# A change to a kernel

A Trainium2 kernel in raw Bass. Each change is traced through the code before it is run; then its result is given, and at the end why.

## The inputs

The reference program's inputs, by name, type and shape:

~~~text
x: float32 [128, 32, 512]
cond_512: float32 [128, 64]
L0_cond_weights: float32 [4, 32, 32, 3]
L0_cond_biases: float32 [4, 32]
L0_cond_mod_w: float32 [4, 32, 64]
L0_cond_mod_b: float32 [4, 32]
L0_ffn_W: float32 [512, 512]
L0_ffn_bias: float32 [512]
L0_ffn_A: float32 [16, 16, 512]
L0_ffn_Bf: float32 [16, 512, 16]
L0_ffn_coeffs: float32 [16]
L0_ffn_scales: float32 [16]
L1_cond_weights: float32 [4, 32, 32, 3]
L1_cond_biases: float32 [4, 32]
L1_cond_mod_w: float32 [4, 32, 64]
L1_cond_mod_b: float32 [4, 32]
L1_ffn_W_base: float32 [512, 512]
L1_ffn_b_base: float32 [512]
L1_ffn_W_router: float32 [8, 512]
L1_ffn_lora_A: float32 [8, 16, 512]
L1_ffn_lora_B: float32 [8, 512, 16]
L2_cond_weights: float32 [4, 32, 32, 3]
L2_cond_biases: float32 [4, 32]
L2_cond_mod_w: float32 [4, 32, 64]
L2_cond_mod_b: float32 [4, 32]
L2_ffn_gate: float32 [8, 16]
L2_ffn_kernel: float32 [512, 512]
L2_ffn_bias: float32 [512]
L2_ffn_lora_A: float32 [16, 32, 512]
L2_ffn_lora_B: float32 [16, 512, 32]
L2_ffn_lora_A_shared: float32 [32, 512]
L2_ffn_lora_B_shared: float32 [512, 32]
L3_cond_weights: float32 [4, 32, 32, 3]
L3_cond_biases: float32 [4, 32]
L3_cond_mod_w: float32 [4, 32, 64]
L3_cond_mod_b: float32 [4, 32]
L3_ffn_W_up: float32 [512, 512]
L3_ffn_gate_w: float32 [4, 512]
L3_ffn_expert_bias: float32 [4]
L3_ffn_lora_A: float32 [4, 8, 512]
L3_ffn_lora_B: float32 [4, 512, 8]
~~~

## The kernel

This version passes the check below. Parts that the changes do not touch are left out, as marked.

~~~python
from contextlib import ExitStack
import numpy as np
import concourse.bass as bass
from concourse import mybir
SAMPLES, CH, LEN = 128, 32, 512
LAYERS, CONVS, TAPS, STYLE = 4, 4, 3, 64
P = 128
PH = P // CH
Q = LEN // PH
TILE = PH
TILES = 4
GROUP = TILE * TILES
ITERS = SAMPLES // (2 * GROUP)
PAIR = 2 * GROUP
HALO = Q + 2
E1, R1 = 8, 16
N2, R2 = 16, 32
E3, R3 = 4, 8
SCALE = 1.0 / float(np.sqrt(CH * TAPS ** 2))
EPS = 1e-08
Z1 = E1 * R1 + E1
Z23 = 2 * R2
LORA1_SCALE = 2.0
LOWEST = -3.0e38
F32 = mybir.dt.float32
F32R = mybir.dt.float32r
PASSES = ((0, 0), (0, 1), (1, 0))
ALU = mybir.AluOpType
ACT = mybir.ActivationFunctionType
AX = mybir.AxisListType
HI_A = (0, 1, 2, 3)
HI_B = (5, 4, 7, 6)
LO = (0, 1, 2, 3)
LO_ODD = (1, 0, 3, 2)
PLACED = (
# ... lines 36 to 39 left out
MIXED = (
# ... lines 41 to 45 left out
NP, NM = len(PLACED), len(MIXED)
C0_MID, C0_LEFT, C0_RIGHT = (0, 6), 4, 5
C2_A, C2_B, C2_SIDES = 10, 14, 18
NUP = sum(1 for b in MIXED if b[0] == 1)
UP_A, UP_B, UP_LEFT, UP_RIGHT = 0, 4, 8, 10
DN = NUP
UP_ODD = NM
T_A, T_B, T_S, T_DA, T_DB = 0, 512, 896, 1024, 1152
T_COLS = 1280
# ... lines 55 to 57 left out
    for n, (conv, rows, shift, o) in enumerate(blocks):
# ... lines 59 to 72 left out
def blocks_of(nc, eng, queue, keep, cw, coef, conv, lo, hi, tmp, done, base):
# ... lines 74 to 76 left out
    def tap(t):
        return cw[:, :, conv, t].unsqueeze(2).broadcast_to((P, LAYERS, n, CH))
    def factor(t):
        return coef[:, t, lo:hi].unsqueeze(1).unsqueeze(3).broadcast_to((P, LAYERS, n, CH))
    eng.tensor_tensor(out, tap(0), factor(0), ALU.mult).then_inc(done, 1)
    for t in (1, 2):
        eng.tensor_tensor(part, tap(t), factor(t), ALU.mult).then_inc(done, 1)
        queue.wait_ge(done, base + 2 * t)
        eng.tensor_tensor(out, out, part, ALU.add).then_inc(done, 1)
        queue.wait_ge(done, base + 2 * t + 1)
def weights_program(nc, ctx, io, keep, scratch, style):
    def sb(name, shape, dt=F32):
        return ctx.enter_context(nc.sbuf_tensor(name, shape, dt))
    def sem(name):
        return ctx.enter_context(nc.semaphore(name))
# ... lines 92 to 113 left out
    ps = [ctx.enter_context(nc.psum_tensor(f"w_ps{i}", [P, 512], F32)) for i in range(8)]
# ... lines 115 to 132 left out
    S = slice(R2, 2 * R2)
# ... lines 134 to 143 left out
    with nc.Block() as block:
        @block.sync
        def _(sp):
# ... lines 147 to 151 left out
            ):
                sp.dma_start(dst, src).then_inc(loaded[name], 16)
            for l in (1, 2, 3):
                if l == 1:
# ... lines 156 to 170 left out
        @block.scalar
        def _(act):
            a = nc.scalar
            for name, dst, src in (
# ... lines 175 to 177 left out
            ):
                act.dma_start(dst, src).then_inc(loaded[name], 16)
            act.wait_ge(b3_zero, 1)
            act.dma_start(b3[0:E3 * R3], io["b3"]).then_inc(loaded["b3"], 16)
            n = 0
            for dst, src in (
                (keep["ident"][:], io["ident"]), (keep["iota"][:], io["iota"]), (keep["ob"][:], io["ob"]),
                (keep["wp"][:], io["wp"]), (keep["eb3"][:], io["eb3"]), (keep["cb3"][:], io["cb3"]),
            ):
                act.dma_start(dst, src).then_inc(kept, 16)
                n += 1
            for dst, src in ((style["cond_t"][:], io["cond_t"]), (style["mw"][:], io["mw"]),
                             (style["mb"][:], io["mb"]), (style["cb"][:], io["cb"]), (style["wq"][:], io["wq"])):
                act.dma_start(dst, src).then_inc(styles, 16)
            act.wait_ge(zeroed, 2)
            for name, v, pair in small:
                act.wait_ge(loaded[name], 16)
                a.activation(pair[0], v, ACT.Copy).then_inc(small_hi, 1)
            def layer_hi(l):
                act.wait_ge(loaded[f"w{l}"], 16)
                if l == 0:
                    act.wait_ge(w0_ready, PH)
                a.activation(keep["w"][0][:, l], raw[max(l - 1, 0)][:], ACT.Copy).then_inc(w_hi, 1)
            layer_hi(0)
            for p in range(PH):
                act.wait_ge(a2_done, p + 1)
                a.activation(a2eff[0][:, :, p], ps[p][:, 0:256].rearrange("p (b r) -> p b r", r=R2),
                             ACT.Copy).then_inc(a2_hi, 1)
            for h in range(2):
                act.wait_ge(b2_done, h + 1)
                a.activation(b2eff[0][:, h], ps[4 + h][:], ACT.Copy).then_inc(b2_hi, 1)
            for l in (1, 2, 3):
                layer_hi(l)
            act.wait_ge(blocks_dve, 5)
            for g, row in enumerate(LO_ODD):
                a.activation(keep["wm"][CH * g:CH * (g + 1), :, UP_ODD * CH:(UP_ODD + NUP) * CH],
                             keep["wm"][CH * row:CH * (row + 1), :, 0:NUP * CH], ACT.Copy)
            act.wait_ge(kept, 16 * n)
            act.wait_ge(styles, 16 * 5)
        @block.gpsimd
        def _(pool):
            nc.gpsimd.memset(b3[:], 0.0).then_inc(b3_zero, 1)
            for i in range(2):
                nc.gpsimd.memset(keep["b2"][i][:].bitcast(F32), 0.0).then_inc(zeroed, 1)
            pool.wait_ge(loaded["cw"], 16)
            pool.wait_ge(loaded["coef"], 16)
            blocks_of(nc, nc.gpsimd, pool, keep, cw, coef, 1, NUP, NM, tmp_pool, blocks_pool, 0)
        @block.vector
        def _(dve):
# ... lines 227 to 243 left out
            for p in range(PH):
                dve.wait_ge(w0_done, p + 1)
                v.tensor_tensor(raw[0][:, p], ps[p][:], raw[0][:, p], ALU.add).then_inc(w0_ready, 1)
            for k, (name, x, pair) in enumerate(small):
                dve.wait_ge(small_hi, k + 1)
                v.tensor_tensor(pair[1], x, pair[0].bitcast(F32), ALU.subtract).then_inc(small_lo, 1)
            def layer_lo(l):
                dve.wait_ge(w_hi, l + 1)
                v.tensor_tensor(keep["w"][1][:, l], raw[max(l - 1, 0)][:], keep["w"][0][:, l].bitcast(F32),
                                ALU.subtract).then_inc(w_lo, 1)
            layer_lo(0)
            for p in range(PH):
                dve.wait_ge(a2_hi, p + 1)
                v.tensor_tensor(a2eff[1][:, :, p], ps[p][:, 0:256].rearrange("p (b r) -> p b r", r=R2),
                                a2eff[0][:, :, p].bitcast(F32), ALU.subtract).then_inc(a2_lo, 1)
            for h in range(2):
                dve.wait_ge(b2_hi, h + 1)
                v.tensor_tensor(b2eff[1][:, h], ps[4 + h][:], b2eff[0][:, h].bitcast(F32),
                                ALU.subtract).then_inc(b2_lo, 1)
            for l in (1, 2, 3):
                layer_lo(l)
# ... lines 265 to 285 left out
def factors_program(nc, ctx, io, keep, scratch, style):
    def sb(name, shape, dt=F32):
        return ctx.enter_context(nc.sbuf_tensor(name, shape, dt))
    def sem(name):
        return ctx.enter_context(nc.semaphore(name))
    LK = LAYERS * CONVS
# ... lines 292 to 301 left out
    ps = [ctx.enter_context(nc.psum_tensor(f"f_ps{i}", [P, 512], F32)) for i in range(8)]
    style_done, mod_ready, square_ready, var_done, var_ready, root_ready, chain, tab_ready, tab_out = (
        sem(n) for n in ("style_done", "mod_ready", "square_ready", "var_done", "var_ready", "root_ready",
                         "chain", "tab_ready", "tab_out"))
    with nc.Block() as block:
        @block.sync
        def _(sp):
            sp.wait_ge(tab_ready, 1)
            sp.dma_start(scratch["tab"].rearrange("i p c -> p i c"), tab[:]).then_inc(tab_out, 16)
            sp.wait_ge(tab_out, 16)
        @block.scalar
        def _(act):
            a = nc.scalar
            for l in range(LAYERS):
                act.wait_ge(style_done, l + 1)
                for k in range(CONVS):
                    lk = CONVS * l + k
                    a.activation(s_all[:, l, k], ps[l][:, k * P:(k + 1) * P], ACT.Identity,
                                 bias=mb[:, lk:lk + 1]).then_inc(mod_ready, 1)
                act.wait_ge(mod_ready, CONVS * (l + 1))
                a.activation(s_sq[:, l], s_all[0:CH, l], ACT.Square).then_inc(square_ready, 1)
            for l in range(LAYERS):
                act.wait_ge(var_ready, l + 1)
                a.activation(root[:, l], var[:, l], ACT.Sqrt).then_inc(root_ready, 1)
        @block.vector
        def _(dve):
            v = nc.vector
            v.tensor_tensor(wq[:], wq[:], wq[:], ALU.mult).then_inc(sq, 1)
            dve.wait_ge(sq, 1)
            v.tensor_tensor(wsq[:], wq[:, :, 0], wq[:, :, 1], ALU.add).then_inc(sq, 1)
            dve.wait_ge(sq, 2)
            v.tensor_tensor(wsq[:], wsq[:], wq[:, :, 2], ALU.add).then_inc(sq, 1)
            dve.wait_ge(sq, 3)
            for r in range(PH):
                ins = v.tensor_copy(qrep[:, :, r], wsq[:])
            ins.then_inc(sq, 1)
            steps = 0
            def then(ins):
                nonlocal steps
                steps += 1
                ins.then_inc(chain, 1)
                dve.wait_ge(chain, steps)
            for l in range(LAYERS):
                dve.wait_ge(var_done, l + 1)
                v.tensor_scalar(var[:, l], ps[4 + l][:].rearrange("p (k b) -> p k b", k=CONVS),
                                SCALE * SCALE, EPS, ALU.mult, ALU.add).then_inc(var_ready, 1)
            dve.wait_ge(root_ready, LAYERS)
            then(v.reciprocal(demod[:], root[:]))
# ... lines 350 to 354 left out
            def of(x, k):
                return x[:, :, k].rearrange("p l (i b) -> p i l b", i=ITERS)
            def table(at, k=None):
                n = CONVS if at == T_A else CONVS - 1
                if k is None:
                    return tab[:, :, at:at + LAYERS * PAIR].rearrange("p i (l b) -> p i l b", l=LAYERS)
                return tab[:, :, at:at + LAYERS * n * PAIR].rearrange(
                    "p i (l k b) -> p i l k b", l=LAYERS, k=n)[:, :, :, k]
# ... lines 363 to 398 left out
def main_program(nc, ctx, io, keep, scratch):
    def sb(name, shape, dt=F32):
        return ctx.enter_context(nc.sbuf_tensor(name, shape, dt))
    def sem(name):
        sems.append(ctx.enter_context(nc.semaphore(name)))
        return sems[-1]
    sems = []
    x = [sb(f"x{g}", [P, GROUP, Q]) for g in range(2)]
    tab = sb("tab", [P, T_COLS])
    y3 = [sb(f"y3_{u}", [P, TILE, Q]) for u in range(2)]
    y3t = [sb(f"y3t_{part}", [P, PH, GROUP * CH], F32R) for part in ("hi", "lo")]
    out_t = sb("out_t", [P, GROUP, PH, CH])
    z1 = sb("z1", [P, TILES, P])
    z23 = sb("z23", [P, TILES, P])
    zt = [sb(f"zt_{part}", [P, GROUP * CH], F32R) for part in ("hi", "lo")]
    lg = sb("lg", [P, TILES, 8])
    r_a = sb("r_a", [P, TILES, 8])
    r_b = sb("r_b", [P, TILES, 8])
    oh = sb("oh", [P, TILES, 8])
    oh2 = sb("oh2", [P, TILES, 8])
    ex = sb("ex", [P, TILES, 8])
    m1 = sb("m1", [P, TILES])
    m2 = sb("m2", [P, TILES])
# ... lines 422 to 425 left out
    y1 = [sb(f"y1_{u}", [P, 2, TILE, HALO]) for u in range(2)]
    y2 = [sb(f"y2_{u}", [P, 2, TILE, HALO]) for u in range(2)]
    w, ident = keep["w"], keep["ident"]
    conv_ps = [[ctx.enter_context(nc.psum_tensor(f"conv{u}{h}", [P, TILE, Q], F32)) for h in range(2)]
               for u in range(2)]
    tr_ps = ctx.enter_context(nc.psum_tensor("tr_ps", [P, TILE, PH, CH], F32))
    back_ps = ctx.enter_context(nc.psum_tensor("back_ps", [P, TILE, Q], F32))
    lin_ps = [ctx.enter_context(nc.psum_tensor(f"lin{h}", [P, 512], F32)) for h in range(2)]
    zt_ps = back_ps[:].rearrange("p b q -> p (b q)")
    def z_place(l, t):
        width = Z1 if l == 1 else Z23
        return lin_ps[1 if l == 1 and t == TILES - 1 else 0], (0 if l == 1 and t == TILES - 1 else t * width), width
    x_loaded = [[sem(f"x_loaded{g}{t}") for t in range(TILES)] for g in range(2)]
    tab_loaded = sem("tab_loaded")
    a2_loaded = sem("a2_loaded")
    b2_loaded = sem("b2_loaded")
    stored = sem("stored")
    xs_ready = sem("xs_ready")
    c0_done, up_done, c2_done, dn_done, tr_done = (sem(n) for n in ("c0_done", "up_done", "c2_done", "dn_done", "tr_done"))
    y0_ready, y1a_ready, y1b_ready, y2a_ready, y2b_ready, y3_ready, y3t_ready = (
        sem(n) for n in ("y0_ready", "y1a_ready", "y1b_ready", "y2a_ready", "y2b_ready", "y3_ready", "y3t_ready"))
    lin_done, out_ready, back_done, x_ready = (sem(n) for n in ("lin_done", "out_ready", "back_done", "x_ready"))
    z_done, exp_in, exp_done, z_ready, zt_done, zt_hi, zt_ready, rchain, y3t_hi = (
        sem(n) for n in ("z_done", "exp_in", "exp_done", "z_ready", "zt_done", "zt_hi", "zt_ready", "rchain", "y3t_hi"))
    PHASES = 2 * LAYERS
    def turned_cols(part, t):
        return y3t[part][:, :, P * t:P * (t + 1)].rearrange("q p (b c) -> q p b c", c=CH)
    def before(n, layers):
        return sum(1 for m in range(n) if m // 2 in layers)
    def loop_body(it):
        with nc.Block() as block:
            @block.sync
            def _(sp):
# ... lines 459 to 467 left out
                for g in range(2):
                    n = PHASES - 2 + g
                    for t in range(TILES):
                        sp.wait_ge(x_ready, TILES * n + t + 1)
# ... lines 472 to 478 left out
            def _(pool):
                def scale_x(n, t):
                    l, g = n // 2, n % 2
                    if n:
                        pool.wait_ge(c0_done, TILES * (n - 1) + t + 1)
                    lo = T_S + PAIR * l + GROUP * g + TILE * t
                    nc.gpsimd.tensor_tensor(
                        xs[t][:, :, 1:Q + 1], x[g][:, TILE * t:TILE * (t + 1)],
                        tab[:, lo:lo + TILE].unsqueeze(2).broadcast_to((P, TILE, Q)), ALU.mult).then_inc(xs_ready, 1)
                pool.wait_ge(tab_loaded, 16)
                for g in range(2):
# ... lines 490 to 498 left out
            def _(act):
                a = nc.scalar
                def factors(l, k, n, t, b):
                    col = PAIR * (CONVS * l + k) + GROUP * (n % 2) + TILE * t + b
                    bcol = PAIR * ((CONVS - 1) * l + k) + GROUP * (n % 2) + TILE * t + b
                    return tab[:, T_A + col:T_A + col + 1], tab[:, T_B + bcol:T_B + bcol + 1]
                def half(n, t, k, y, done, ready):
                    act.wait_ge(done, TILES * n + t + 1)
                    for b in range(TILE):
                        s, c = factors(n // 2, k, n, t, b)
                        ins = a.activation(y[t % 2][:, 0, b, 1:Q + 1], conv_ps[t % 2][0][:, b], ACT.Identity,
                                           bias=c, scale=s)
                    ins.then_inc(ready, 1)
                def up(n, t):
                    half(n, t, 1, y1, up_done, y1a_ready)
                def third(n, t):
                    half(n, t, 2, y2, c2_done, y2a_ready)
                def first(n, t):
                    act.wait_ge(c0_done, TILES * n + t + 1)
                    for b in range(TILE):
                        s, c = factors(n // 2, 0, n, t, b)
                        ins = a.activation(y0[t % 2][:, b, 1:Q + 1], conv_ps[t % 2][1][:, b], ACT.Identity,
                                           bias=c, scale=s)
                    ins.then_inc(y0_ready, 1)
                def turned(n, t):
                    act.wait_ge(tr_done, TILES * n + t + 1)
                    a.activation(turned_cols(0, t), tr_ps[:].rearrange("q b p c -> q p b c"), ACT.Copy).then_inc(y3t_hi, 1)
                def adapter(n):
                    if n // 2 == 1:
                        act.wait_ge(exp_in, before(n, (1,)) + 1)
                        a.activation(ex[:], r_a[:], ACT.Exp).then_inc(exp_done, 1)
                def adapter_turned(n):
                    if n // 2:
                        act.wait_ge(zt_done, before(n, (1, 2, 3)) + 1)
                        a.activation(zt[0][:], zt_ps, ACT.Copy).then_inc(zt_hi, 1)
                def linear_out(n):
                    l = n // 2
                    for p in range(PH):
                        act.wait_ge(lin_done, PH * n + p + 1)
                        src = lin_ps[p % 2][:].rearrange("q (b c) -> q b c", c=CH)
                        if l < 3:
                            ins = a.activation(out_t[:, :, p], src, ACT.Identity,
                                               bias=keep["ob"][:, PH * l + p:PH * l + p + 1])
                        else:
                            ins = a.activation(out_t[:, :, p], src, ACT.Copy)
                        ins.then_inc(out_ready, 1)
                act.wait_ge(tab_loaded, 16)
                first(0, 0)
                first(0, 1)
                for n in range(PHASES + 1):
                    m = n - 1
                    for t in range(2):
                        if m >= 0:
                            turned(m, 2 + t)
                        if n < PHASES:
                            up(n, t)
                    if m >= 0:
                        adapter(m)
                    if n < PHASES:
                        third(n, 0)
                        third(n, 1)
                    if m >= 0:
                        adapter_turned(m)
                        linear_out(m)
                    if n < PHASES:
                        first(n, 2)
                        first(n, 3)
                        for t in range(2):
                            turned(n, t)
                            up(n, 2 + t)
                        third(n, 2)
                        third(n, 3)
                    if n < PHASES - 1:
                        first(n + 1, 0)
                        first(n + 1, 1)
            @block.vector
            def _(dve):
                v = nc.vector
                steps = 0
                def then(ins):
                    nonlocal steps
                    steps += 1
                    ins.then_inc(rchain, 1)
                    dve.wait_ge(rchain, steps)
                def evacuate(n, t, k, dst, src, done, ready):
                    l = n // 2
                    dve.wait_ge(done, TILES * n + t + 1)
                    for b in range(TILE):
                        col = PAIR * (CONVS * l + k) + GROUP * (n % 2) + TILE * t + b
                        bcol = PAIR * ((CONVS - 1) * l + k) + GROUP * (n % 2) + TILE * t + b
                        c = tab[:, T_B + bcol:T_B + bcol + 1] if k < 3 else keep["cb3"][:, l:l + 1]
                        ins = v.tensor_scalar(dst[:, b], src[:, b], tab[:, T_A + col:T_A + col + 1], c,
                                              ALU.mult, ALU.add)
                    ins.then_inc(ready, 1)
                def up(n, t):
                    evacuate(n, t, 1, y1[t % 2][:, 1, :, 1:Q + 1], conv_ps[t % 2][1], up_done, y1b_ready)
                def third(n, t):
                    evacuate(n, t, 2, y2[t % 2][:, 1, :, 1:Q + 1], conv_ps[t % 2][1], c2_done, y2b_ready)
                def down(n, t):
                    evacuate(n, t, 3, y3[t % 2][:], conv_ps[t % 2][0], dn_done, y3_ready)
                def residual(n, t):
                    dve.wait_ge(back_done, TILES * n + t + 1)
                    xt = x[n % 2][:, TILE * t:TILE * (t + 1)]
                    v.tensor_tensor(xt, back_ps[:], xt, ALU.add).then_inc(x_ready, 1)
                def turned(n, t):
                    dve.wait_ge(y3t_hi, TILES * n + t + 1)
                    v.tensor_tensor(turned_cols(1, t), tr_ps[:].rearrange("q b p c -> q p b c"),
                                    turned_cols(0, t).bitcast(F32), ALU.subtract).then_inc(y3t_ready, 1)
                def wide(small, e):
                    return small[:].unsqueeze(2).broadcast_to((P, TILES, e))
                def best(scores, e, mask, top):
                    iota = keep["iota"][:, 0:e].unsqueeze(1).broadcast_to((P, TILES, e))
                    then(v.tensor_reduce(top[:], scores, AX.X, ALU.max))
                    then(v.tensor_tensor(r_b[:, :, 0:e], scores, wide(top, e), ALU.is_equal))
                    then(v.tensor_tensor(r_b[:, :, 0:e], r_b[:, :, 0:e], iota, ALU.mult))
                    then(v.tensor_reduce(ix[:], r_b[:, :, 0:e], AX.X, ALU.min))
                    then(v.tensor_tensor(mask[:, :, 0:e], wide(ix, e), iota, ALU.is_equal))
                def gated(n):
                    l = n // 2
                    if l == 0:
                        return
                    dve.wait_ge(z_done, before(n, (1, 2, 3)) + 1)
                    if l == 2:
                        for t in range(TILES):
                            ps, at, width = z_place(l, t)
                            ins = v.tensor_copy(z23[:, t, 0:width], ps[:, at:at + width])
                        ins.then_inc(z_ready, 1)
                        return
                    e, r = (E1, R1) if l == 1 else (E3, R3)
                    for t in range(TILES):
                        ps, at, width = z_place(l, t)
                        src = ps[:, at + e * r:at + e * r + e]
                        if l == 1:
                            ins = v.tensor_copy(lg[:, t], src)
                        else:
                            ins = v.tensor_tensor(lg[:, t, 0:e], src, keep["eb3"][:], ALU.add)
                    then(ins)
                    best(lg[:, :, 0:e], e, oh, m1)
                    if l == 1:
                        v.tensor_tensor(r_a[:], lg[:], wide(m1, e), ALU.subtract).then_inc(exp_in, 1)
                        then(v.scalar_tensor_tensor(out=lg[:], in0=oh[:], scalar=LOWEST, in1=lg[:],
                                                    op0=ALU.mult, op1=ALU.add))
                        best(lg[:], e, oh2, m2)
                        then(v.tensor_tensor(oh[:], oh[:], oh2[:], ALU.add))
                        dve.wait_ge(exp_done, before(n, (1,)) + 1)
                        then(v.tensor_tensor(oh[:], oh[:], ex[:], ALU.mult))
                        then(v.tensor_reduce(den[:], oh[:], AX.X, ALU.add))
                        then(v.reciprocal(den[:], den[:]))
                        then(v.tensor_tensor(oh[:], oh[:], wide(den, e), ALU.mult))
                        then(v.tensor_scalar(oh[:], oh[:], LORA1_SCALE, None, ALU.mult))
                    z = z1 if l == 1 else z23
                    for t in range(TILES):
                        ps, at, width = z_place(l, t)
                        ins = v.tensor_tensor(
                            z[:, t, 0:e * r].rearrange("p (e r) -> p e r", r=r),
                            ps[:, at:at + e * r].rearrange("p (e r) -> p e r", r=r),
                            oh[:, t, 0:e].unsqueeze(2).broadcast_to((P, e, r)), ALU.mult)
                        if l == 3:
                            ins = v.tensor_copy(z23[:, t, e * r:width], ps[:, at + e * r:at + width])
                    ins.then_inc(z_ready, 1)
                def adapter_turned(n):
                    if n // 2:
                        dve.wait_ge(zt_hi, before(n, (1, 2, 3)) + 1)
                        v.tensor_tensor(zt[1][:], zt_ps, zt[0][:].bitcast(F32), ALU.subtract).then_inc(zt_ready, 1)
                dve.wait_ge(tab_loaded, 16)
                for n in range(PHASES + 1):
                    m = n - 1
                    for t in range(2):
                        if m >= 0:
                            turned(m, 2 + t)
                        if n < PHASES:
                            up(n, t)
                    if m >= 0:
                        gated(m)
                    if n < PHASES:
                        third(n, 0)
                        third(n, 1)
                    if m >= 0:
                        adapter_turned(m)
                    if n < PHASES:
                        down(n, 0)
                    if m >= 0:
                        residual(m, 0)
                        residual(m, 1)
                    if n < PHASES:
                        down(n, 1)
                    for t in range(2):
                        if n < PHASES:
                            turned(n, t)
                        if m >= 0:
                            residual(m, 2 + t)
                        if n < PHASES:
                            up(n, 2 + t)
                    if n < PHASES:
                        third(n, 2)
                        third(n, 3)
                        down(n, 2)
                        down(n, 3)
            @block.tensor
            def _(pe):
                def mm(out, weights, l, first_block, blocks, rhs, start, stop):
                    return pe.matmul(out, weights[:, l, first_block * CH:(first_block + blocks) * CH], rhs,
                                     start=start, stop=stop, skip_group_check=True)
# ... lines 702 to 718 left out
                def conv_up(n, t):
                    l, u, tau = n // 2, t % 2, TILES * n + t
                    pe.wait_ge(y0_ready, tau + 1)
                    if tau >= 2:
                        pe.wait_ge(y3_ready, tau - 1)
                    y, at = y0[u], (0, UP_ODD)[u]
                    mm(conv_ps[u][0][:], wm, l, at + UP_A, 4, y[:, :, 1:Q + 1], True, False)
                    mm(conv_ps[u][1][:], wm, l, at + UP_B, 4, y[:, :, 1:Q + 1], True, False)
                    mm(conv_ps[u][0][0:2 * CH], wm, l, at + UP_LEFT, 2, y[:, :, 0:Q], False, True)
                    mm(conv_ps[u][1][2 * CH:P], wm, l, at + UP_RIGHT, 2, y[:, :, 2:Q + 2], False, True).then_inc(up_done, 1)
                def conv2(n, t):
                    l, u, tau = n // 2, t % 2, TILES * n + t
                    pe.wait_ge(y1a_ready, tau + 1)
                    pe.wait_ge(y1b_ready, tau + 1)
                    ya, yb = y1[u][:, 0], y1[u][:, 1]
                    pa, pb = conv_ps[u]
                    at = PAIR * l + GROUP * (n % 2) + TILE * t
                    mm(pa[:], wp, l, C2_A, 4, ya[:, :, 1:Q + 1], True, False)
                    mm(pa[:, :, 0], wp, l, C2_A, 4, tab[:, T_DA + at:T_DA + at + TILE], False, False)
                    mm(pb[:], wp, l, C2_B, 4, yb[:, :, 1:Q + 1], True, False)
                    mm(pb[:, :, Q - 1], wp, l, C2_B, 4, tab[:, T_DB + at:T_DB + at + TILE], False, False)
                    mm(pa[0:CH], wp, l, C2_SIDES, 1, yb[:, :, 0:Q], False, True)
                    mm(pa[3 * CH:P], wp, l, C2_SIDES + 1, 1, yb[:, :, 1:Q + 1], False, True)
                    mm(pb[CH:2 * CH], wp, l, C2_SIDES + 2, 1, ya[:, :, 1:Q + 1], False, True)
                    mm(pb[2 * CH:3 * CH], wp, l, C2_SIDES + 3, 1, ya[:, :, 2:Q + 2], False, True).then_inc(c2_done, 1)
                def conv_down(n, t):
                    l, u, tau = n // 2, t % 2, TILES * n + t
                    pe.wait_ge(y2a_ready, tau + 1)
                    pe.wait_ge(y2b_ready, tau + 1)
                    ya, yb = y2[u][:, 0], y2[u][:, 1]
                    ps = conv_ps[u][0]
                    for o in LO:
                        mm(ps[CH * o:CH * (o + 1)], wm, l, DN + o, 1, ya[:, :, 1:Q + 1] if o < 3 else ya[:, :, 2:Q + 2], True, False)
                    for o in LO:
                        ins = mm(ps[CH * o:CH * (o + 1)], wm, l, DN + 4 + o, 1, yb[:, :, 0:Q] if o == 0 else yb[:, :, 1:Q + 1], False, True)
                    ins.then_inc(dn_done, 1)
                def turn(n, t):
                    tau = TILES * n + t
                    pe.wait_ge(y3_ready, tau + 1)
                    if tau:
                        pe.wait_ge(y3t_ready, tau)
                    for b in range(TILE):
                        ins = pe.transpose(tr_ps[:, b].rearrange("q p c -> q (p c)"), y3[t % 2][:, b], ident[:])
                    ins.then_inc(tr_done, 1)
                def adapter(n):
                    l, g = n // 2, n % 2
                    if l == 0:
                        return
                    pe.wait_ge(y3t_ready, TILES * (n + 1))
                    pe.wait_ge(out_ready, PH * n)
                    if l == 2:
                        pe.wait_ge(a2_loaded, 16 * 4)
                    a_l = (None, keep["a1"], [a[:, g] for a in keep["a2"]], keep["a3"])[l]
                    for t in range(TILES):
                        ps, at, width = z_place(l, t)
                        for p in range(PH):
                            for i, (yi, ai) in enumerate(PASSES):
                                ins = pe.matmul(ps[:, at:at + width], y3t[yi][:, p, P * t:P * (t + 1)], a_l[ai][:, p],
                                                start=(p == 0 and i == 0), stop=(p == PH - 1 and i == 2))
                    ins.then_inc(z_done, 1)
                def adapter_turn(n):
                    l = n // 2
                    if l == 0:
                        return
                    pe.wait_ge(z_ready, before(n, (1, 2, 3)) + 1)
                    pe.wait_ge(x_ready, TILES * n)
                    for t in range(TILES):
                        ins = pe.transpose(zt_ps[:, P * t:P * (t + 1)], (z1 if l == 1 else z23)[:, t], ident[:])
                    ins.then_inc(zt_done, 1)
                def linear(n):
                    l, g = n // 2, n % 2
                    pe.wait_ge(y3t_ready, TILES * (n + 1))
                    if l == 2:
                        pe.wait_ge(b2_loaded, 16 * 4)
                    b_l = (None, keep["b1"], [b[:, g] for b in keep["b2"]], keep["b3"])[l]
                    for p in range(PH):
                        if PH * n + p >= 2:
                            pe.wait_ge(out_ready, PH * n + p - 1)
                        ps = lin_ps[p % 2]
                        for k in range(PH):
                            for i, (wi, yi) in enumerate(PASSES):
                                ins = pe.matmul(ps[:], w[wi][:, l, k, p * Q:(p + 1) * Q], y3t[yi][:, k],
                                                start=(k == 0 and i == 0), stop=(k == PH - 1 and i == 2 and l == 0))
                        if l:
                            if p == 0:
                                pe.wait_ge(zt_ready, before(n, (1, 2, 3)) + 1)
                            for i, (bi, zi) in enumerate(PASSES):
                                ins = pe.matmul(ps[:], b_l[bi][:, p * Q:(p + 1) * Q], zt[zi][:], start=False, stop=(i == 2))
                        ins.then_inc(lin_done, 1)
                def turn_back(n, t):
                    if t == 0:
                        pe.wait_ge(out_ready, PH * (n + 1))
                    if TILES * n + t:
                        pe.wait_ge(x_ready, TILES * n + t)
                    for b in range(TILE):
                        ins = pe.transpose(back_ps[:, b], out_t[:, TILE * t + b].rearrange("q p c -> q (p c)"), ident[:])
                    ins.then_inc(back_done, 1)
                pe.wait_ge(tab_loaded, 16)
                conv0_pair(0, 0)
                for n in range(PHASES + 1):
                    m = n - 1
                    for t in range(2):
                        if m >= 0:
                            turn(m, 2 + t)
                        if n < PHASES:
                            conv_up(n, t)
                    if m >= 0:
                        adapter(m)
                    if n < PHASES:
                        conv2(n, 0)
                        conv2(n, 1)
                    if m >= 0:
                        adapter_turn(m)
                        linear(m)
                    if n < PHASES:
                        conv_down(n, 0)
                    if m >= 0:
                        turn_back(m, 0)
                    if n < PHASES:
                        conv0_pair(n, 2)
                    if m >= 0:
                        turn_back(m, 1)
                    if n < PHASES:
                        conv_down(n, 1)
                    for t in range(2):
                        if n < PHASES:
                            turn(n, t)
                        if m >= 0:
                            turn_back(m, 2 + t)
                        if n < PHASES:
                            conv_up(n, 2 + t)
                    if n < PHASES:
                        conv2(n, 2)
                        conv2(n, 3)
                        conv_down(n, 2)
                    if n < PHASES - 1:
                        conv0_pair(n + 1, 0)
                    if n < PHASES:
                        conv_down(n, 3)
        nums = [s.num for s in sems]
        nc.gpsimd.sem_clear(range(min(nums), max(nums) + 1))
        nc.all_engine_barrier()
    with nc.Block() as block:
        @block.vector
        def _(dve):
            for g in range(2):
                nc.vector.memset(y0[g][:, :, 0:HALO:HALO - 1], 0.0)
                for y in (y1[g], y2[g]):
                    nc.vector.memset(y[:, :, :, 0:HALO:HALO - 1], 0.0)
            for t in range(TILES):
                nc.vector.memset(xs[t][:, :, 0:HALO:HALO - 1], 0.0)
            nc.vector.memset(z23[:], 0.0)
    with nc.Fori(0, ITERS) as it:
        loop_body(it)
def build(nc, io):
    with ExitStack() as ctx:
        def sb(name, shape, dt=F32):
            return ctx.enter_context(nc.sbuf_tensor(name, shape, dt))
        def pair(name, shape):
            return [sb(f"{name}_{part}", shape, F32R) for part in ("hi", "lo")]
        keep = {
            "wp": sb("w_placed", [P, LAYERS, NP * CH]),
            "wm": sb("w_mixed", [P, LAYERS, (NM + NUP) * CH]),
            "w": pair("w_lin", [P, LAYERS, PH, LEN]),
            "ob": sb("ob", [P, 3 * PH]),
            "ident": sb("ident", [P, P]),
            "iota": sb("iota", [P, 8]),
            "a1": pair("a1", [P, PH, Z1]),
            "b1": pair("b1", [P, LEN]),
            "a2": pair("a2_cur", [P, 2, PH, Z23]),
            "b2": pair("b2_cur", [P, 2, LEN]),
            "eb3": sb("eb3", [P, E3]),
            "cb3": sb("cb3", [P, LAYERS]),
            "a3": pair("a3", [P, PH, Z23]),
            "b3": pair("b3", [P, LEN]),
        }
        scratch = {
            "tab": nc.dram_tensor("tab_scratch", [ITERS, P, T_COLS], F32).ap(),
            "a2": nc.dram_tensor("a2_scratch", [2, P, 8, PH, R2], F32).ap(),
            "b2": nc.dram_tensor("b2_scratch", [2, 8, R2, LEN], F32).ap(),
        }
        with ExitStack() as outer:
            lk = LAYERS * CONVS
            style = {name: outer.enter_context(nc.sbuf_tensor(name, shape, F32)) for name, shape in (
                ("cond_t", [STYLE, SAMPLES]), ("mw", [STYLE, lk, P]), ("mb", [P, lk]), ("cb", [P, lk]),
                ("wq", [CH, lk, TAPS, CH]))}
            with ExitStack() as inner:
                weights_program(nc, inner, io, keep, scratch, style)
            with ExitStack() as inner:
                factors_program(nc, inner, io, keep, scratch, style)
        with ExitStack() as inner:
            main_program(nc, inner, io, keep, scratch)
def placed_blocks(cw_in):
    where = block_coefficients(PLACED)
    out = np.zeros((PH, CH, LAYERS, NP, CH), np.float32)
    for g, t, n in zip(*np.nonzero(where)):
        out[g, :, :, n] = cw_in[:, :, PLACED[n][0], t]
    return out.reshape(P, LAYERS, NP * CH)
def host_layout(i):
    c = np.ascontiguousarray
    def cols(a):
        return c(a.reshape(a.shape[:-1] + (Q, PH)).swapaxes(-1, -2).reshape(a.shape))
    def rows(a):
        return c(a.reshape((Q, PH) + a.shape[1:]))
    def rep(a):
        return c(np.tile(a, (PH,) + (1,) * (a.ndim - 1)))
    def every(a):
        return c(np.tile(a[None], (P, 1)))
# ... lines 927 to 941 left out
    return {k: c(a) for k, a in {
        "x": x,
        "cond_t": i["cond_512"].T,
        "mw": np.tile(mod_w.transpose(3, 0, 1, 2).reshape(STYLE, lk, CH), (1, 1, PH)),
# ... lines 946 to 957 left out
        "iota": np.tile(np.arange(8, dtype=np.float32) - 8.0, (P, 1)),
# ... lines 959 to 962 left out
        "delta": np.tile(np.eye(R2, dtype=np.float32), (PH, 1)),
# ... lines 964 to 970 left out
def kernel(**inputs):
    import concourse.bacc as bacc
    from concourse.bass_utils import run_bass_kernel_spmd
    arrays = host_layout({k: np.asarray(v) for k, v in inputs.items()})
    nc = bacc.Bacc("TRN2", target_bir_lowering=False, num_devices=1)
    io = {k: nc.dram_tensor(f"in_{k}", a.shape, mybir.dt.from_np(a.dtype), kind="ExternalInput").ap()
          for k, a in arrays.items()}
    io["out"] = nc.dram_tensor("out_x", arrays["x"].shape, F32, kind="ExternalOutput").ap()
    build(nc, io)
    r = run_bass_kernel_spmd(nc, [{f"in_{k}": a for k, a in arrays.items()}], core_ids=[0])
    y = r.results[0]["out_x"].reshape(2 * ITERS, PH, CH, GROUP, Q)
    return np.ascontiguousarray(y.transpose(0, 3, 2, 4, 1)).reshape(SAMPLES, CH, LEN)
~~~

## The check

Each version is built for the chip and then run in the instruction-level simulator with its race detector on. The run must end, and the outputs must be finite and agree with the reference within bounds. A version can fail by a data race, a semaphore race, a deadlock, NaN or inf, wrong values, a read of memory that it has not written, or a refusal by the build. The simulator fills memory that was never written with NaN and refuses most reads of bytes that still belong to an earlier tile. The race detector takes semaphore waits and drains, with what follows from them, as order. Queue order serves between TensorE's matmuls and transposes, except in the row-tile case below; on another engine it does not order a compute instruction's write after an earlier compute instruction's read, whatever the distance. It also counts as data races, when nothing orders them, two engines on one PSUM bank and 32-partition quadrant, reads included; two matmuls from different row tiles of one tiling mode into one bank and quadrant; and two Pool instructions in which different Q7 cores both read or both write the same 16 partitions, the cores being counted from each operand's start partition. A wait on an engine's compute instruction covers its earlier compute instructions. Most reads of SBUF or PSUM bytes last written under another tensor's name are refused, padding included.

## Change 1, to the kernel above

~~~diff
--- before.py
+++ after.py
@@ -408,8 +408,9 @@
     y3 = [sb(f"y3_{u}", [P, TILE, Q]) for u in range(2)]
     y3t = [sb(f"y3t_{part}", [P, PH, GROUP * CH], F32R) for part in ("hi", "lo")]
     out_t = sb("out_t", [P, GROUP, PH, CH])
-    z1 = sb("z1", [P, TILES, P])
-    z23 = sb("z23", [P, TILES, P])
+    z_raw = sb("z_raw", [P, GROUP * CH])
+    logits = sb("logits", [E1, GROUP * CH])
+    z = sb("z", [P, TILES, P])
     zt = [sb(f"zt_{part}", [P, GROUP * CH], F32R) for part in ("hi", "lo")]
     lg = sb("lg", [P, TILES, 8])
     r_a = sb("r_a", [P, TILES, 8])
@@ -432,9 +433,7 @@
     back_ps = ctx.enter_context(nc.psum_tensor("back_ps", [P, TILE, Q], F32))
     lin_ps = [ctx.enter_context(nc.psum_tensor(f"lin{h}", [P, 512], F32)) for h in range(2)]
     zt_ps = back_ps[:].rearrange("p b q -> p (b q)")
-    def z_place(l, t):
-        width = Z1 if l == 1 else Z23
-        return lin_ps[1 if l == 1 and t == TILES - 1 else 0], (0 if l == 1 and t == TILES - 1 else t * width), width
+    z_ps, logit_ps = lin_ps
     x_loaded = [[sem(f"x_loaded{g}{t}") for t in range(TILES)] for g in range(2)]
     tab_loaded = sem("tab_loaded")
     a2_loaded = sem("a2_loaded")
@@ -445,8 +444,9 @@
     y0_ready, y1a_ready, y1b_ready, y2a_ready, y2b_ready, y3_ready, y3t_ready = (
         sem(n) for n in ("y0_ready", "y1a_ready", "y1b_ready", "y2a_ready", "y2b_ready", "y3_ready", "y3t_ready"))
     lin_done, out_ready, back_done, x_ready = (sem(n) for n in ("lin_done", "out_ready", "back_done", "x_ready"))
-    z_done, exp_in, exp_done, z_ready, zt_done, zt_hi, zt_ready, rchain, y3t_hi = (
-        sem(n) for n in ("z_done", "exp_in", "exp_done", "z_ready", "zt_done", "zt_hi", "zt_ready", "rchain", "y3t_hi"))
+    z_done, z_raw_ready, z_turned, exp_in, exp_done, z_ready, zt_done, zt_hi, zt_ready, rchain, y3t_hi = (
+        sem(n) for n in ("z_done", "z_raw_ready", "z_turned", "exp_in", "exp_done", "z_ready", "zt_done", "zt_hi",
+                         "zt_ready", "rchain", "y3t_hi"))
     PHASES = 2 * LAYERS
     def turned_cols(part, t):
         return y3t[part][:, :, P * t:P * (t + 1)].rearrange("q p (b c) -> q p b c", c=CH)
@@ -524,13 +524,25 @@
                     act.wait_ge(tr_done, TILES * n + t + 1)
                     a.activation(turned_cols(0, t), tr_ps[:].rearrange("q b p c -> q p b c"), ACT.Copy).then_inc(y3t_hi, 1)
                 def adapter(n):
+                    l = n // 2
+                    if l:
+                        act.wait_ge(z_done, before(n, (1, 2, 3)) + 1)
+                    if l == 1:
+                        a.activation(z_raw[:], z_ps[:], ACT.Copy)
+                        a.activation(logits[:], logit_ps[0:E1], ACT.Copy).then_inc(z_raw_ready, 1)
+                    elif l == 2:
+                        a.activation(zt[0][0:Z23], z_ps[0:Z23], ACT.Copy).then_inc(zt_hi, 1)
+                    elif l == 3:
+                        a.activation(z_raw[0:Z23], z_ps[0:Z23], ACT.Copy).then_inc(z_raw_ready, 1)
+                def exponentials(n):
                     if n // 2 == 1:
                         act.wait_ge(exp_in, before(n, (1,)) + 1)
                         a.activation(ex[:], r_a[:], ACT.Exp).then_inc(exp_done, 1)
                 def adapter_turned(n):
-                    if n // 2:
-                        act.wait_ge(zt_done, before(n, (1, 2, 3)) + 1)
-                        a.activation(zt[0][:], zt_ps, ACT.Copy).then_inc(zt_hi, 1)
+                    if n // 2 in (1, 3):
+                        rows = E1 * R1 if n // 2 == 1 else E3 * R3
+                        act.wait_ge(zt_done, before(n, (1, 3)) + 1)
+                        a.activation(zt[0][0:rows], zt_ps[0:rows], ACT.Copy).then_inc(zt_hi, 1)
                 def linear_out(n):
                     l = n // 2
                     for p in range(PH):
@@ -556,6 +568,9 @@
                         adapter(m)
                     if n < PHASES:
                         third(n, 0)
+                    if m >= 0:
+                        exponentials(m)
+                    if n < PHASES:
                         third(n, 1)
                     if m >= 0:
                         adapter_turned(m)
@@ -615,24 +630,16 @@
                     then(v.tensor_tensor(mask[:, :, 0:e], wide(ix, e), iota, ALU.is_equal))
                 def gated(n):
                     l = n // 2
-                    if l == 0:
-                        return
-                    dve.wait_ge(z_done, before(n, (1, 2, 3)) + 1)
-                    if l == 2:
-                        for t in range(TILES):
-                            ps, at, width = z_place(l, t)
-                            ins = v.tensor_copy(z23[:, t, 0:width], ps[:, at:at + width])
-                        ins.then_inc(z_ready, 1)
+                    if l not in (1, 3):
                         return
                     e, r = (E1, R1) if l == 1 else (E3, R3)
-                    for t in range(TILES):
-                        ps, at, width = z_place(l, t)
-                        src = ps[:, at + e * r:at + e * r + e]
-                        if l == 1:
-                            ins = v.tensor_copy(lg[:, t], src)
-                        else:
-                            ins = v.tensor_tensor(lg[:, t, 0:e], src, keep["eb3"][:], ALU.add)
-                    then(ins)
+                    dve.wait_ge(z_turned, before(n, (1, 3)) + 1)
+                    if l == 1:
+                        then(v.tensor_copy(lg[:], logit_ps[:, 0:TILES * E1].rearrange("p (t e) -> p t e", e=E1)))
+                    else:
+                        then(v.tensor_tensor(lg[:, :, 0:e], z_ps[:, 0:TILES * Z23].rearrange("p (t c) -> p t c", c=Z23)
+                                             [:, :, e * r:e * r + e],
+                                             keep["eb3"][:].unsqueeze(1).broadcast_to((P, TILES, e)), ALU.add))
                     best(lg[:, :, 0:e], e, oh, m1)
                     if l == 1:
                         v.tensor_tensor(r_a[:], lg[:], wide(m1, e), ALU.subtract).then_inc(exp_in, 1)
@@ -646,20 +653,21 @@
                         then(v.reciprocal(den[:], den[:]))
                         then(v.tensor_tensor(oh[:], oh[:], wide(den, e), ALU.mult))
                         then(v.tensor_scalar(oh[:], oh[:], LORA1_SCALE, None, ALU.mult))
-                    z = z1 if l == 1 else z23
+                    width = P if l == 1 else Z23
                     for t in range(TILES):
-                        ps, at, width = z_place(l, t)
                         ins = v.tensor_tensor(
                             z[:, t, 0:e * r].rearrange("p (e r) -> p e r", r=r),
-                            ps[:, at:at + e * r].rearrange("p (e r) -> p e r", r=r),
+                            z_ps[:, t * width:t * width + e * r].rearrange("p (e r) -> p e r", r=r),
                             oh[:, t, 0:e].unsqueeze(2).broadcast_to((P, e, r)), ALU.mult)
-                        if l == 3:
-                            ins = v.tensor_copy(z23[:, t, e * r:width], ps[:, at + e * r:at + width])
                     ins.then_inc(z_ready, 1)
-                def adapter_turned(n):
-                    if n // 2:
+                def adapter_turned(n, layers):
+                    l = n // 2
+                    if l in layers:
+                        rows = (0, E1 * R1, Z23, E3 * R3)[l]
+                        src = z_ps if l == 2 else zt_ps
                         dve.wait_ge(zt_hi, before(n, (1, 2, 3)) + 1)
-                        v.tensor_tensor(zt[1][:], zt_ps, zt[0][:].bitcast(F32), ALU.subtract).then_inc(zt_ready, 1)
+                        v.tensor_tensor(zt[1][0:rows], src[0:rows], zt[0][0:rows].bitcast(F32),
+                                        ALU.subtract).then_inc(zt_ready, 1)
                 dve.wait_ge(tab_loaded, 16)
                 for n in range(PHASES + 1):
                     m = n - 1
@@ -669,12 +677,15 @@
                         if n < PHASES:
                             up(n, t)
                     if m >= 0:
+                        adapter_turned(m, (2,))
+                    if n < PHASES:
+                        third(n, 0)
+                    if m >= 0:
                         gated(m)
                     if n < PHASES:
-                        third(n, 0)
                         third(n, 1)
                     if m >= 0:
-                        adapter_turned(m)
+                        adapter_turned(m, (1, 3))
                     if n < PHASES:
                         down(n, 0)
                     if m >= 0:
@@ -769,27 +780,41 @@
                     if l == 2:
                         pe.wait_ge(a2_loaded, 16 * 4)
                     a_l = (None, keep["a1"], [a[:, g] for a in keep["a2"]], keep["a3"])[l]
-                    for t in range(TILES):
-                        ps, at, width = z_place(l, t)
+                    products = [(z_ps, 0, P), (logit_ps, P, E1)] if l == 1 else [(z_ps, 0, Z23)]
+                    for ps, col, rows in products:
                         for p in range(PH):
-                            for i, (yi, ai) in enumerate(PASSES):
-                                ins = pe.matmul(ps[:, at:at + width], y3t[yi][:, p, P * t:P * (t + 1)], a_l[ai][:, p],
+                            for i, (ai, yi) in enumerate(PASSES):
+                                ins = pe.matmul(ps[0:rows], a_l[ai][:, p, col:col + rows], y3t[yi][:, p],
                                                 start=(p == 0 and i == 0), stop=(p == PH - 1 and i == 2))
                     ins.then_inc(z_done, 1)
+                def to_tokens(n):
+                    l = n // 2
+                    if l not in (1, 3):
+                        return
+                    rows = P if l == 1 else Z23
+                    pe.wait_ge(z_raw_ready, before(n, (1, 3)) + 1)
+                    for t in range(TILES):
+                        tokens = slice(P * t, P * (t + 1))
+                        ins = pe.transpose(z_ps[:, rows * t:rows * (t + 1)], z_raw[0:rows, tokens], ident[0:rows, 0:rows])
+                        if l == 1:
+                            ins = pe.transpose(logit_ps[:, E1 * t:E1 * (t + 1)], logits[:, tokens], ident[0:E1, 0:E1])
+                    ins.then_inc(z_turned, 1)
                 def adapter_turn(n):
                     l = n // 2
-                    if l == 0:
+                    if l not in (1, 3):
                         return
-                    pe.wait_ge(z_ready, before(n, (1, 2, 3)) + 1)
+                    rows = E1 * R1 if l == 1 else E3 * R3
+                    pe.wait_ge(z_ready, before(n, (1, 3)) + 1)
                     pe.wait_ge(x_ready, TILES * n)
                     for t in range(TILES):
-                        ins = pe.transpose(zt_ps[:, P * t:P * (t + 1)], (z1 if l == 1 else z23)[:, t], ident[:])
+                        ins = pe.transpose(zt_ps[0:rows, P * t:P * (t + 1)], z[:, t, 0:rows], ident[:])
                     ins.then_inc(zt_done, 1)
                 def linear(n):
                     l, g = n // 2, n % 2
                     pe.wait_ge(y3t_ready, TILES * (n + 1))
                     if l == 2:
                         pe.wait_ge(b2_loaded, 16 * 4)
+                        pe.wait_ge(zt_ready, before(n, (1, 2, 3)) + 1)
                     b_l = (None, keep["b1"], [b[:, g] for b in keep["b2"]], keep["b3"])[l]
                     for p in range(PH):
                         if PH * n + p >= 2:
@@ -800,7 +825,7 @@
                                 ins = pe.matmul(ps[:], w[wi][:, l, k, p * Q:(p + 1) * Q], y3t[yi][:, k],
                                                 start=(k == 0 and i == 0), stop=(k == PH - 1 and i == 2 and l == 0))
                         if l:
-                            if p == 0:
+                            if p == 0 and l != 2:
                                 pe.wait_ge(zt_ready, before(n, (1, 2, 3)) + 1)
                             for i, (bi, zi) in enumerate(PASSES):
                                 ins = pe.matmul(ps[:], b_l[bi][:, p * Q:(p + 1) * Q], zt[zi][:], start=False, stop=(i == 2))
@@ -826,6 +851,9 @@
                         adapter(m)
                     if n < PHASES:
                         conv2(n, 0)
+                    if m >= 0:
+                        to_tokens(m)
+                    if n < PHASES:
                         conv2(n, 1)
                     if m >= 0:
                         adapter_turn(m)
@@ -867,7 +895,6 @@
                     nc.vector.memset(y[:, :, :, 0:HALO:HALO - 1], 0.0)
             for t in range(TILES):
                 nc.vector.memset(xs[t][:, :, 0:HALO:HALO - 1], 0.0)
-            nc.vector.memset(z23[:], 0.0)
     with nc.Fori(0, ITERS) as it:
         loop_body(it)
 def build(nc, io):
~~~

### Trace

1. The diff, hunk by hunk.
   - SBUF: `z1` and `z23` go. `z_raw [128,512]`, `logits [8,512]` and `z [128,4,128]` come in, all F32.
   - PSUM names: `z_place` goes, and `z_ps, logit_ps = lin_ps`.
   - Semaphores: `z_raw_ready` and `z_turned` are added.
   - ACT: `adapter` copies PSUM to `z_raw`, `logits` or `zt[0]`; `exponentials` is split off and sits between the two `third` calls; `adapter_turned` covers layers 1 and 3.
   - DVE: `gated` takes layers 1 and 3, waits on `z_turned` and moves after `third(n, 0)`; `adapter_turned` is called twice.
   - PE: adapter products have swapped operands; `to_tokens` is new; `adapter_turn` skips layer 2; `linear` waits earlier for layer 2.
   - The `z23` memset goes.

2. Space. PH=4, Q=128, GROUP=16, HALO=130, NP=22 (C2_SIDES 18 plus 4), NUP=12, NM=20.
   - `keep`, bytes per partition: 11264 + 16384 + 65536 + 48 + 512 + 32 + 4352 + 4096 + 4096 + 8192 + 16 + 16 + 2048 + 4096 = 120688.
   - Main: x 16384, tab 5120, y3 4096, y3t 16384, out_t 8192, three new tiles 6144, zt 4096, six small tiles 768, four [P,4] tiles 64, y0 4160, xs 8320, y1 and y2 16640; sum 90368.
   - Total 211056, against 208 KiB = 212992 from the Trainium skill's SBUF page (224 less 16 of descriptor scratch, given as approximate). About 1.9 KB remains; padding of the small tiles costs near 0.1 KB. The declarations at 422 to 425 are left out; the names used but not printed (`ix`, `den`, `xs`, `y0`) are counted. It fits on these numbers.

3. Adapter shapes, layer 1. `a_l[ai][:, p, 0:128]` is stationary [128,128], `y3t[yi][:, p]` moves [128,512], and the output is `z_ps[0:128]`, one 2 KiB bank. The second product uses columns 128:136 into `logit_ps[0:8]`. Unpacking `(ai, yi)` from PASSES gives hi·hi, hi·lo, lo·hi, the same three terms. Each group starts and stops within its own bank, one after the other. Layers 2 and 3 use 64 rows. The wait `out_ready >= PH*n` frees both banks from the previous `linear_out`.

4. Transposes. `z_raw[0:rows, tokens]` is [rows,128], identity [rows,rows], output [128,rows]. Layer 1 fills columns 0 to 511 of `z_ps` and 0 to 31 of `logit_ps`; layer 3 fills 0 to 255 of `z_ps`. Does K=8 or K=64 bring two row tiles into one bank? All start at partition 0, so within each mode there is one row tile. The K=128 products are separated from them by `z_raw_ready`, and the later `linear` by `z_ready`.

5. The printed reads agree. `lg` takes `logit_ps[:, 0:32]` as (4,8). Layer 3 takes columns 32:36 of each 64-wide block, which is the former `at + e*r`. `z_ps` at `t*width` uses 128 or 64, matching `rows * t`. Each DVE instruction has one PSUM tensor input, so the one-input limit holds.

6. Counts, n=2 to 7. `z_done` and `zt_hi` rise once in every one of the six phases, waited 1 to 6. `z_raw_ready`, `z_turned`, `z_ready` and `zt_done` rise for n=2,3,6,7, waited 1,2,3,4 by `before(n, (1, 3)) + 1`. For n=6, `before(6,(1,3))` is 2, so the wait is 3, the third increment. `zt_ready` rises six times, with layer 2's from the first DVE call.

7. Can the order lock? Take m=2, n=3.
   - PE: adapter, conv2(3,0), `to_tokens` waiting for ACT's copies.
   - ACT: `adapter` needs only `z_done`, then third(3,0), then `exponentials`.
   - DVE: third(3,0), then `gated`, needing `z_turned`; midway it needs `exp_done`, which ACT reaches after third(3,0) without needing third(3,1).
   - PE goes on to conv2(3,1), then `adapter_turn`, fed by `gated`; DVE's third(3,1) follows and then `adapter_turned(m, (1, 3))`. No cycle.
   - For m=4, DVE's first call needs only ACT's `adapter`. For m=7, n=8, the conv steps vanish and the chain is the same.

8. Bank sharing on `lin_ps`. ACT's reads end before `z_raw_ready`; PE writes; DVE reads after `z_turned`; PE's `linear` follows `adapter_turn`'s `z_ready` wait, which covers the earlier `logit_ps` read. In layer 2 ACT reads `z_ps`, then DVE after `zt_hi`. Could `linear` overwrite the bank during DVE's subtraction? The new wait on `zt_ready` stands ahead of the p loop, so p=0 cannot.

9. `back_ps`. Layer 2 no longer touches it, so losing the `x_ready` wait there is harmless: `turn_back` has its own `x_ready` wait. In layers 1 and 3 `turn_back(n,0)` waits for `out_ready`, hence for `linear` and `zt_ready`, so the DVE read is over.

10. Are `zt` rows stale or unwritten? `linear` reads all 128 rows. Layer 1 writes rows 0:128 of both parts first (E1*R1=128), so nothing is NaN. In layer 2 rows 64:127 hold layer 1 values; `keep["b2"]` was memset to zero whole, and the a2 width is 64. In layer 3 rows 32:127 are old; raw `b3` was memset to 0 and only `b3[0:E3 * R3]`, rows 0:31, is loaded. The b2 reload DMAs and the `small` list are left out; the printed layout leaves those rows zero, giving finite times zero.

11. Overwrites. `zt[0]` for layer 2 is written after `z_done(n)`, which PE issues after `linear(n-1)`; TensorE matmuls complete in program order by the Trainium skill, and the wait covers them. That `linear` had waited `zt_ready`, so DVE's read is over too. `z_raw` and `logits` are rewritten after the next `z_done`, past `to_tokens`. `z` is rewritten after the next `z_turned`, past `adapter_turn`. `z` columns read (0:128, then 0:32) are exactly those written, so the removed memset leaves no gap. `oh` and `lg` are reused after `z_turned`, which follows a `z_ready` wait on PE.

12. Weighing. No certain fault remains; the residual risks are the roughly 1.9 KB of SBUF slack and the unseen b2 loads. The riskiest new access is layer 2's read of `z_ps` by ACT and DVE just before `linear` reuses the bank, closed by `pe.wait_ge(zt_ready, before(n, (1, 2, 3)) + 1)` under `if l == 2`. The forecast is that the version passes.

Verdict before the run: it passes the check (chance of passing: 85 in 100).

### Result

The version passed the check.

## Why change 1 passed

A near version failed with a data race:

~~~text
PsumBankConflict: PSUM bank conflict (core 0): PE WRITE(lin0) and the earlier DVE READ(lin0) both use PSUM bank 6, partitions 0-31, and nothing orders them: the earlier instruction is DVE instruction #432 and engine PE is only synchronized with DVE instructions through #431.
Prior Instruction I-1829 : DVE TensorTensor wait:S[zt_hi]>=3 out=[dt.float32r@zt_lo_set:[[512, 64], [1, 512]]] in=[dt.float32@lin0_set:[[512, 64], [1, 512]], dt.float32@zt_hi_set:[[512, 64], [1, 512]]] op=AluOpType.subtract  update:S[zt_ready]++1
[cut]
~~~

From that version to this one:

~~~diff
--- before.py
+++ after.py
@@ -815,4 +815,5 @@
                     if l == 2:
                         pe.wait_ge(b2_loaded, 16 * 4)
+                        pe.wait_ge(zt_ready, before(n, (1, 2, 3)) + 1)
                     b_l = (None, keep["b1"], [b[:, g] for b in keep["b2"]], keep["b3"])[l]
                     for p in range(PH):
@@ -825,5 +826,5 @@
                                                 start=(k == 0 and i == 0), stop=(k == PH - 1 and i == 2 and l == 0))
                         if l:
-                            if p == 0:
+                            if p == 0 and l != 2:
                                 pe.wait_ge(zt_ready, before(n, (1, 2, 3)) + 1)
                             for i, (bi, zi) in enumerate(PASSES):
~~~

The weakest place is layer 2. `z_ps` is `lin_ps[0]`, and the change makes DVE subtract straight from it in `adapter_turned(m, (2,))`. PE's `linear` then writes its first product, p=0, into the same bank. At n=4 the wait `out_ready >= 15` gives nothing, because `adapter` already waited for 16 and it speaks only of ACT's reads of the previous phase.

What holds is `pe.wait_ge(zt_ready, before(n, (1, 2, 3)) + 1)` under `if l == 2`, ahead of the p loop. The subtraction carries `.then_inc(zt_ready, 1)`.

The near version kept that wait inside `if p == 0`, after the twelve weight matmuls of p=0. Its message names a PE write to lin0 and DVE's I-1829, a subtraction of 64 rows behind `zt_hi>=3`, which is n=4. PE was synchronized only through DVE #431, one short of #432. The PE instruction is cut; likely it is the first matmul of `linear(4)`.

Layers 1 and 3 can keep the late wait: their subtraction reads `zt_ps`, and `adapter_turn` waits on `z_ready`, after DVE's last read of `lin_ps`.

The deciding rule stands in the message and on the Trainium skill's PSUM page: two engines on one bank and quadrant need a semaphore order.

On a chip. No chip run of this version is shown, and a pass in the simulator leaves that open.

The trace in hindsight. Step 8 decided it: it asked whether `linear` could overwrite the bank during DVE's subtraction and closed that with the `zt_ready` wait ahead of the p loop, the line the near version lacked.

Recounted: 120688 + 90368 = 211056 bytes, 1936 below 212992; `before(6,(1,3))` is 2; `zt_ready` rises six times.

Step 2 rested on a guess for padding ("near 0.1 KB") and on left-out declarations and block tables; the pass settles that the build finds space. Step 10 rested on the left-out `small` list and b2 loads; the pass shows no NaN or wrong values from the old `zt` rows in the simulated run.

To carry over. When a change makes another engine read a PSUM bank directly that TensorE soon reuses, check that the wait for that read stands before the first matmul writing the bank, not merely before the matmul that consumes the result.
